# A change to a kernel

A Trainium2 kernel in raw Bass. Each change is traced through the code before it is run; then its result is given, and at the end why.

## The inputs

The reference program's inputs, by name, type and shape:

~~~text
x: float32 [16, 256, 512]
ctx_1024: float32 [16, 256, 512]
g_xattn: float32 [1]
g_ffn: float32 [1]
L0_xattn_Wq: float32 [512, 512]
L0_xattn_Wkv: float32 [512, 1024]
L0_ffn_gate_w: float32 [512, 8]
L0_ffn_gate_b: float32 [8]
L0_ffn_w1: float32 [8, 512, 512]
L0_ffn_b1: float32 [8, 512]
L0_ffn_w2: float32 [8, 512, 512]
L0_ffn_b2: float32 [8, 512]
L0_ffn_w3: float32 [8, 512, 512]
L0_ffn_b3: float32 [8, 512]
~~~

## The kernel

This version passes the check below. Parts that the changes do not touch are left out, as marked.

~~~python
from contextlib import ExitStack
import numpy as np
import concourse.bass as bass
from concourse import mybir
F32 = mybir.dt.float32
F32R = mybir.dt.float32r
I32 = mybir.dt.int32
U32 = mybir.dt.uint32
BF16 = mybir.dt.bfloat16
ALU = mybir.AluOpType
ACT = mybir.ActivationFunctionType
AX_X = mybir.AxisListType.X
P = 128
B, S, D, E = 16, 256, 512, 8
TOK = B * S
TOPK = 2
DC = D // P
RC = S // P
TILE = 352
CHUNKS = [(a, min(P, TILE - a)) for a in range(0, TILE, P)]
TH = len(CHUNKS)
EXPERTS_OWN = (TH * D + DC * D + 3 * DC * TILE) * 4 + 224
TILES_MAX = -(-TOK // TILE)
NT_MIN = -(-TOK * TOPK // TILE)
NT = (TOK * TOPK + E * (TILE - 1)) // TILE
REGION = TILES_MAX * TILE
NSLOT = E * REGION
GLO = 32
EPS = 1e-5
SCALE = 1.0 / float(np.sqrt(D))
def need(eng, sem, value):
    if not isinstance(value, int) or value > 0:
        eng.wait_ge(sem, value)
def exists(m, count):
    return not isinstance(m, int) or 0 <= m < count
def pipeline(eng, body, first, loop_first, loop_end, end):
    assert (loop_end - loop_first) % 2 == 0
    for i in range(first, loop_first):
        body(i, i % 2)
    with eng.Fori(loop_first, loop_end - 1, 2) as i:
        body(i, loop_first % 2)
        body(i + 1, (loop_first + 1) % 2)
    for i in range(loop_end, end):
        body(i, i % 2)
BATCHES = (-1, 3, B - 3, B - 1)
AHEAD = 4
KNOWN = B - 4
EARLY = 8
NSEND = 2 + B - KNOWN - 1
assert EARLY <= (KNOWN * S * TOPK - E * (TILE - 1)) // TILE and EARLY >= AHEAD + 2
def tile_pipeline(eng, body, tiles):
    with eng.Fori(2, tiles - AHEAD) as j:
        body(j, AHEAD + 1)
    for left in range(AHEAD, 0, -1):
        body(tiles - left, left)
def has_tile(ahead, left):
    return ahead < left
def flamingo_block(nc, x, x_t, ctx_t, g_xattn, g_ffn, wq_t, wk_t, wv, gate_w, gate_b,
                   w1, w2, w3, b1, b2, b3, out, xn2_dram, slot_tok, slot_w):
    x_v = x.rearrange("b (c p) d -> b p c d", p=P)
    out_v = out.rearrange("b (c p) d -> b p c d", p=P)
    xn2_v = xn2_dram.rearrange("(b c p) d -> b p c d", c=RC, p=P)
    slot_pair = nc.dram_tensor("slot_pair", (NSLOT, 2), U32).ap()
    w_dram = [w1, w2, w3]
    b_dram = [b1, b2, b3]
    with ExitStack() as ctx:
        def sem(name):
            return ctx.enter_context(nc.semaphore(name))
        def alloc(stack, name, shape, dt):
            return stack.enter_context(nc.sbuf_tensor(name, shape, dt))
        ident = alloc(ctx, "ident", [P, P], F32)
# ... lines 72 to 74 left out
        tg_ffn = alloc(ctx, "tg_ffn", [P, 1], F32)
        g_raw = alloc(ctx, "g_raw", [P, 2], F32)
        wq_mean = alloc(ctx, "wq_mean", [P, DC, 2], F32)
# ... lines 78 to 84 left out
        tokall = alloc(ctx, "tokall", [P, B * RC], U32)
        base = alloc(ctx, "base", [P, RC, E], F32)
# ... lines 87 to 91 left out
        v_sum = alloc(ctx, "v_sum", [P, E, DC], F32)
# ... lines 93 to 197 left out
            h_hi, h_lo = [h_hi0, h_hi1], [h_lo0, h_lo1]
            w_hi, w_lo = [w_hi0, w_hi1, w_hi2], [w_lo0, w_lo1, w_lo2]
        with ExitStack() as ph:
            vs = alloc(ph, "vs", [P, E, DC], F32)
            vs_part = alloc(ph, "vs_part", [P, 2, E, DC], BF16)
            vs_rest = alloc(ph, "vs_rest", [P, E, DC], F32)
            v3 = alloc(ph, "v3", [P, DC, 3, E], F32)
            v_rows = alloc(ph, "v_rows", [P, 2, D], F32)
            v24 = alloc(ph, "v24", [3 * E, D], BF16)
        bank = [ctx.enter_context(nc.psum_tensor(f"bank{n}", [P, 512], F32)) for n in range(8)]
        bS = bank[0]
# ... lines 209 to 212 left out
        bA = [bank[3], bank[4], bank[5], bank[6]]
        def layer_banks(n, m):
            first = {(0, 0): (0, 1, 2, 3), (0, 1): (4, 5, 6, 2), (1, 0): (2, 3, 0, 1)}
            own = (0, 1, 2, 3) if n == 1 else (4, 5, 6, 7)
            return [bank[b] for b in (first.get((n, m), own) if isinstance(m, int) else own)]
        def row_banks(m):
            first = {0: (1, 2, 0), 1: (4, 5, 6), 2: (3, 0, 1)}
            return [bank[b] for b in (first.get(m, (0, 1, 2)) if isinstance(m, int) else (0, 1, 2))]
        def gate_banks(m):
            return [bank[0], bank[1]] if isinstance(m, int) and m == B - 1 else bG
        R_LOGIT = bR[0:E, 0:S]
        R_LOGIT_LOW = bR[GLO:GLO + E, 0:S]
        R_IND = bR[0:3 * E, 0:S]
        R_PROB = bR[:, 256:256 + RC * E]
        R_RANK = bR[:, 288:288 + RC * E]
        R_TOT = bR[:, 304:304 + RC * E]
        s_iota = sem("s_iota")
        s_pool_const = sem("s_pool_const")
        s_conv = sem("s_conv")
        s_zero = sem("s_zero")
# ... lines 233 to 236 left out
        s_wk_in = [sem(f"s_wk_in{n}") for n in range(DC)]
        s_wv_in = sem("s_wv_in")
        s_wq_hi, s_wk_hi, s_wv_hi, s_gw_hi = sem("s_wq_hi"), sem("s_wk_hi"), sem("s_wv_hi"), sem("s_gw_hi")
        s_wq_lo, s_wk_lo, s_wv_lo, s_gw_lo = sem("s_wq_lo"), sem("s_wk_lo"), sem("s_wv_lo"), sem("s_gw_lo")
        a_mm, a_his, a_los = sem("a_mm"), sem("a_his"), sem("a_los")
        x_in, c_in = sem("x_in"), sem("c_in")
        ln1_stat, ln1_small, xt_in = sem("ln1_stat"), sem("ln1_small"), sem("xt_in")
        s_gw_zero = sem("s_gw_zero")
        s_wq_sum, s_wq_mean, s_wq_c = sem("s_wq_sum"), sem("s_wq_mean"), sem("s_wq_c")
        ln2_stat, ln2_small, xn2_ready = sem("ln2_stat"), sem("ln2_small"), sem("xn2_ready")
        c_his, c_los = sem("c_his"), sem("c_los")
        xt_his, xt_los = sem("xt_his"), sem("xt_los")
        qa_done, qa_his, qa_los = sem("qa_done"), sem("qa_his"), sem("qa_los")
# ... lines 250 to 265 left out
        l_done = [sem(f"l_done{n}") for n in range(3)]
        relu_done = [sem(f"relu_done{n}") for n in range(2)]
        h_his = [sem(f"h_his{n}") for n in range(2)]
        h_los = [sem(f"h_los{n}") for n in range(2)]
        bn_step, gate_step = sem("bn_step"), sem("gate_step")
        tail_small, wsum_step, part_done = sem("tail_small"), sem("wsum_step"), sem("part_done")
        v_step, vt_done, v24_ready = sem("v_step"), sem("vt_done"), sem("v24_ready")
        o_done, out_sent = sem("o_done"), sem("out_sent")
        res_dve, res_copied, res_pool = sem("res_dve"), sem("res_copied"), sem("res_pool")
        NTOP, NSTEP = 10, 9
        NEARLY, NTAB = 15, 20
        waited = {name: sem(f"waited_{name}") for name in ("sp", "act", "pool", "dve", "pe")}
        def buf(m, parity):
            return m - KNOWN + 1 if isinstance(m, int) and m > KNOWN else parity
        def sends_by_end(n):
            return sum(1 for m in range(B) if buf(m, m % 2) == n)
        def wait_alone(eng, name):
            eng.sem_inc(waited[name], 1)
        def tiles_in_use(eng):
            eng.wait_ge(table_step, NTAB)
            return eng.value_load(extra[0:1, 0:1], min_val=0, max_val=NT - NT_MIN) + NT_MIN
        block = ctx.enter_context(nc.Block())
        @block.sync
        def _(sp):
            for n in range(DC):
                sp.dma_start(wq_raw[:, n], wq_t[:, n]).then_inc(s_wq_in[n], 16)
                sp.dma_start(wk_raw[:, n], wk_t[:, n]).then_inc(s_wk_in[n], 16)
            sp.dma_start(xt_raw[:], x_t[0]).then_inc(xt_in, 16)
            sp.dma_start(g_raw[:, 0:1], g_xattn.rearrange("(a n) -> a n", a=1).broadcast_to([P, 1])).then_inc(s_small, 16)
            sp.dma_start(g_raw[:, 1:2], g_ffn.rearrange("(a n) -> a n", a=1).broadcast_to([P, 1])).then_inc(s_small, 16)
            sp.dma_start(gw_raw[:], gate_w).then_inc(s_small, 16)
            sp.dma_start(gb[:], gate_b.rearrange("(e n) -> e n", n=1)).then_inc(s_small, 16)
            sp.dma_start(x_all[:, 0], x_v[0]).then_inc(x_in, 16)
            sp.dma_start(wv_raw[:], wv).then_inc(s_wv_in, 16)
            sp.wait_ge(s_zero, 1)
            zero_rows = slot_pair.rearrange("(h p n) a -> h p (n a)", h=2, p=P)
            for n in range(2):
# ... lines 303 to 305 left out
                sp.dma_start(xn2_v[bass.ds(m, 1)].rearrange("a p c d -> p a c d"),
                             xn2[:].rearrange("p (a c) d -> p a c d", a=1)).then_inc(xn2_out, 16)
            def batch(b, parity):
                if exists(b + 1, B):
                    need(sp, c_los, b + 1)
                    sp.dma_start(c_raw[:], ctx_t[b + 1] if isinstance(b, int) else
                                 ctx_t[bass.ds(b + 1, 1)].rearrange("a p c s -> (a p) c s")).then_inc(c_in, 16)
# ... lines 313 to 387 left out
            def tile(j, left):
                if has_tile(1, left):
                    load_w(2, j + 1)
                    load_b(1, j + 1)
                if has_tile(2, left):
                    load_w(1, j + 2)
                    load_b(0, j + 2)
                if has_tile(3, left):
                    load_w(0, j + 3)
                if has_tile(1, left):
                    load_b(2, j + 1)
                    load_wb(j + 1)
                if has_tile(4, left):
                    load_idx(j + 4)
# ... lines 402 to 405 left out
                sp.wait_ge(pair_sent[n], 16 * RC * TOPK * sends_by_end(n))
            tile_pipeline(sp, tile, tiles)
            for b in range(B):
                sp.wait_ge(res_dve, RC * (b + 1) - (b + 1) // 2)
                if b % 2 == 1:
                    sp.wait_ge(res_pool, (b + 1) // 2)
                sp.dma_start(out_v[b], x_all[:, b]).then_inc(out_sent, 16)
            sp.wait_ge(out_sent, 16 * B)
        @block.gpsimd
        def _(pool):
# ... lines 416 to 426 left out
            pool.iota(iota_i[:], pattern=[[1, E]], base=0, channel_multiplier=0).then_inc(s_iota, 1)
            pool.iota(ebase_i[:], pattern=[[REGION, E]], base=0, channel_multiplier=0).then_inc(s_iota, 1)
            pool.iota(jidx_i[:], pattern=[[1, NT]], base=0, channel_multiplier=0).then_inc(s_iota, 1)
            pool.iota(tokall[:], pattern=[[P, B * RC]], base=0, channel_multiplier=1).then_inc(s_iota, 1)
            pool.wait_ge(s_pool_const, 5)
            def inverse_deviation(mv, rn, done, m):
                wait_alone(pool, "pool")
                pool.tensor_scalar(rn[:, 0, :], mv[:, :, 1], EPS, None, ALU.add).then_inc(done, 1)
                pool.wait_ge(done, 4 * m + 1)
                pool.tensor_tensor(rn[:, 1, :], rn[:, 0, :], mhalf[:], ALU.pow).then_inc(done, 1)
                pool.wait_ge(done, 4 * m + 2)
                wait_alone(pool, "pool")
# ... lines 439 to 454 left out
            def send_pairs(m, parity):
                k = buf(m, parity)
                need(pool, slot_step, NSTEP * (m + 1))
                if isinstance(m, int) and m == 0:
                    pool.wait_ge(s_zero_dma, 32)
                wait_alone(pool, "pool")
                for n in range(RC * TOPK):
                    pool.indirect_dma_start(slot_pair, bass.IndirectOffsetOnAxis(ap=slot_u[:, k, n:n + 1], axis=0),
                                            pair[:, k, n], None).then_inc(pair_sent[k], 16)
# ... lines 464 to 492 left out
                    pool.wait_ge(h_his[n], 2 * m + k + 1)
                    pool.tensor_tensor(h_lo[n][:, 2 * k:2 * k + 2], h[:, 2 * k:2 * k + 2],
                                       h_hi[n][:, 2 * k:2 * k + 2].bitcast(F32), ALU.subtract).then_inc(h_los[n], 1)
            pipeline(pool, batch, *BATCHES)
            gather(1)
            send_pairs(B - 3, (B - 3) % 2)
            norm2_scale(B - 1)
# ... lines 500 to 509 left out
            def tile(j, left):
                if has_tile(0, left):
                    h_low(1, j)
                if has_tile(1, left):
                    h_low(0, j + 1)
                if has_tile(3, left):
                    gather(j + 3)
            tiles = tiles_in_use(pool)
            pool.wait_ge(xn2_out, 16 * B)
            tile_pipeline(pool, tile, tiles)
            for n in range(3, B * RC, 4):
                pool.wait_ge(res_copied, n // 4 + 1)
                row = x_all[:, n // RC, n % RC]
                pool.tensor_tensor(row, v_rows[:, (n // 4) % 2], row, ALU.add).then_inc(res_pool, 1)
        @block.scalar
        def _(act):
# ... lines 526 to 531 left out
            def xt_high(m):
                act.wait_ge(xt_in, 16 * (m + 1))
                need(act, qa_done, 2 * m)
                act.activation(xt_hi[:], xt_raw[:], ACT.Copy).then_inc(xt_his, 1)
            def v_high(m):
                need(act, pv_done, 2 * m)
                for k in range(RC):
                    need(act, v_done, 2 * m + k + 1)
                    act.activation(v_hi[:, k], bV[k][:], ACT.Copy).then_inc(v_his, 1)
            def context_high(m):
                need(act, c_in, 16 * (m + 1))
                need(act, v_done, 2 * m)
                act.activation(c_hi[:], c_raw[:], ACT.Copy).then_inc(c_his, 1)
            def pt_high(m):
                need(act, tp_done, m + 1)
                act.activation(pt_hi[:], bS[:].rearrange("p (c s) -> p c s", c=RC), ACT.Copy).then_inc(pt_his, 1)
# ... lines 548 to 552 left out
                                   ACT.Copy).then_inc(gt_his, 1)
            def qa_high(m):
                need(act, sc_done, m)
                for k in range(2):
                    need(act, qa_done, 2 * m + k + 1)
                    act.activation(qa_hi[:, 2 * k:2 * k + 2], bQ[k][:].rearrange("p (c s) -> p c s", c=2),
                                   ACT.Copy).then_inc(qa_his, 1)
# ... lines 560 to 563 left out
            def norm2(m):
                need(act, ln2_small, 4 * (m + 1))
                need(act, tg_done, 2 * m)
                need(act, xn2_out, 16 * m)
                for c in range(RC):
                    act.activation(xn2[:, c], x_all[:, bass.ds(m, 1), c].rearrange("p a d -> p (a d)"),
                                   ACT.Identity, bias=rn2[:, 3, c:c + 1], scale=rn2[:, 1, c:c + 1]
                                   ).then_inc(xn2_ready, 1)
            def batch(b, parity):
# ... lines 573 to 575 left out
                    norm2(b - 1)
                if exists(b, B):
                    v_high(b)
                if exists(b + 1, B):
                    context_high(b + 1)
                if exists(b, B):
                    pt_high(b)
# ... lines 583 to 589 left out
                    xt_high(b + 2)
            for n in range(DC):
                act.wait_ge(s_wq_mean, n + 1)
                act.activation(wq_raw[:, n], wq_raw[:, n], ACT.Identity, bias=wq_mean[:, n, 1:2]).then_inc(s_wq_c, 1)
                act.wait_ge(s_wq_c, n + 1)
                act.activation(wq_hi[:, n], wq_raw[:, n], ACT.Copy).then_inc(s_wq_hi, 1)
            xt_high(0)
            act.wait_ge(s_wv_in, 16)
            act.activation(wv_hi[:], wv_raw[:], ACT.Copy).then_inc(s_wv_hi, 1)
            for n in range(DC):
                act.wait_ge(a_mm, n + 1)
                act.activation(a_hi[:, n], bA[n][:], ACT.Copy).then_inc(a_his, 1)
            act.wait_ge(s_small, 64)
            act.activation(tg_attn[:], g_raw[:, 0:1], ACT.Tanh).then_inc(s_tanh, 1)
            act.activation(tg_ffn[:], g_raw[:, 1:2], ACT.Tanh).then_inc(s_tanh, 1)
            act.wait_ge(s_gw_zero, 1)
# ... lines 606 to 624 left out
            def et_high(m):
                need(act, l_done[0], 2 * m)
                for c, (a, n) in enumerate(CHUNKS):
                    act.wait_ge(te_done, TH * m + c + 1)
                    act.activation(et_hi[:, :, a:a + n], row_banks(m)[c][:, 0:DC * n].rearrange("p (c s) -> p c s", c=DC),
                                   ACT.Copy).then_inc(et_his, 1)
# ... lines 631 to 653 left out
            def tile(j, left):
                if has_tile(0, left):
                    split_w(2, j)
                    relu(1, j)
                if has_tile(1, left):
                    split_w(1, j + 1)
                    relu(0, j + 1)
                if has_tile(2, left):
                    split_w(0, j + 2)
                    et_high(j + 2)
            tile(1, AHEAD + 1)
            tile_pipeline(act, tile, tiles_in_use(act))
            for n in range(3, B * RC, 4):
                act.wait_ge(o_done, n + 1)
                need(act, res_pool, n // 4 - 1)
                act.activation(v_rows[:, (n // 4) % 2], bank[n % 8][:], ACT.Copy).then_inc(res_copied, 1)
        @block.vector
        def _(dve):
# ... lines 672 to 690 left out
            def low(dst, src, hi, done):
                dve.tensor_tensor(dst, src, hi.bitcast(F32), ALU.subtract).then_inc(done, 1)
            def two(bk):
                return bk[:].rearrange("p (c s) -> p c s", c=2)
# ... lines 695 to 704 left out
                stats(m, st1, mv1, ln1_stat, bn_before(m, True))
            def xt_low(m):
                need(dve, xt_his, m + 1)
                low(xt_lo[:], xt_raw[:], xt_hi[:], xt_los)
            def v_pt_low(m):
                for k in range(RC):
                    need(dve, v_his, 2 * m + k + 1)
                    low(v_lo[:, k], bV[k][:], v_hi[:, k], v_los)
                need(dve, pt_his, m + 1)
                low(pt_lo[:], two(bS), pt_hi[:], pt_los)
# ... lines 715 to 738 left out
                                ).then_inc(slot_step, 1)
                dve.tensor_copy(both[:, :, :, 1].bitcast(F32), top[:, :, 0:TOPK]).then_inc(slot_step, 1)
            def qa_low(m):
                for k in range(2):
                    need(dve, qa_his, 2 * m + k + 1)
                    low(qa_lo[:, 2 * k:2 * k + 2], two(bQ[k]), qa_hi[:, 2 * k:2 * k + 2], qa_los)
            def gate_softmax(m):
# ... lines 746 to 863 left out
            def bn_before(m, first_norm):
                if first_norm:
                    seconds = m - 1 if not isinstance(m, int) else max(0, m - 1)
                    return RC * (m + seconds)
                firsts = m + 2 if not isinstance(m, int) else min(B, m + 2)
                return RC * (m + firsts)
            def wq_minus_mean(n):
                dve.wait_ge(s_wq_in[n], 16)
                dve.tensor_reduce(wq_mean[:, n, 0:1], wq_raw[:, n], AX_X, ALU.add).then_inc(s_wq_sum, 1)
                dve.wait_ge(s_wq_sum, n + 1)
                dve.tensor_scalar(wq_mean[:, n, 1:2], wq_mean[:, n, 0:1], -1.0 / D, None, ALU.mult).then_inc(s_wq_mean, 1)
            wq_minus_mean(0)
            for n in range(DC):
                dve.wait_ge(s_wk_in[n], 16)
                dve.tensor_copy(wk_hi[:, n], wk_raw[:, n]).then_inc(s_wk_hi, 1)
                dve.wait_ge(s_wk_hi, n + 1)
                low(wk_lo[:, n], wk_raw[:, n], wk_hi[:, n], s_wk_lo)
                dve.wait_ge(s_wq_hi, n + 1)
                low(wq_lo[:, n], wq_raw[:, n], wq_hi[:, n], s_wq_lo)
                if n + 1 < DC:
                    wq_minus_mean(n + 1)
            xt_low(0)
            for n in range(DC):
                dve.wait_ge(a_his, n + 1)
# ... lines 888 to 894 left out
            def w_low(n, m):
                dve.wait_ge(w_his[n], m + 1)
                low(w_lo[n][:], w_raw[n][:], w_hi[n][:], w_los[n])
# ... lines 898 to 904 left out
            def et_low(m):
                for c, (a, n) in enumerate(CHUNKS):
                    dve.wait_ge(et_his, TH * m + c + 1)
                    low(et_lo[:, :, a:a + n], row_banks(m)[c][:, 0:DC * n].rearrange("p (c s) -> p c s", c=DC),
                        et_hi[:, :, a:a + n], et_los)
            def weighted_sum(m):
                dve.wait_ge(b_in[2], 16 * (m + 1))
                dve.wait_ge(wb_in, 16 * (m + 1))
                dve.tensor_scalar(nb3[:], bias[2][:], -1.0, None, ALU.mult).then_inc(wsum_step, 1)
                dve.tensor_reduce(wsum[:], wb[:, :, 1], AX_X, ALU.add).then_inc(wsum_step, 1)
                dve.wait_ge(wsum_step, 2 * m + 2)
                for oc in range(DC):
                    if oc % 2 == 0:
                        dve.wait_ge(l_done[2], 2 * m + oc // 2 + 1)
                    z = layer_banks(2, m)[oc][:, 0:TILE]
                    dve.scalar_tensor_tensor(out=z, in0=z, scalar=nb3[:, oc:oc + 1], in1=wb[:, :, 1],
                                             op0=ALU.max, op1=ALU.mult,
                                             accum_out=acc[:, oc:oc + 1]).then_inc(tail_small, 1)
                    dve.wait_ge(tail_small, DC * m + oc + 1)
                need(dve, v_acc, 2 * m)
                dve.scalar_tensor_tensor(out=part[:], in0=bias[2][:], scalar=wsum[:, 0:1], in1=acc[:],
                                         op0=ALU.mult, op1=ALU.add).then_inc(part_done, 1)
                dve.wait_ge(part_done, m + 1)
                dve.tensor_tensor(v_add[:], part[:].unsqueeze(1).broadcast_to([P, E, DC]),
                                  tile_onehot[:, :, bass.ds(m, 1)].broadcast_to([P, E, DC]), ALU.mult
                                  ).then_inc(v_acc, 1)
                dve.wait_ge(v_acc, 2 * m + 1)
                dve.tensor_tensor(v_sum[:], v_sum[:], v_add[:], ALU.add).then_inc(v_acc, 1)
# ... lines 933 to 966 left out
            def tile(j, left):
                if has_tile(0, left):
                    w_low(2, j)
                    h_high(1, j)
                if has_tile(1, left):
                    w_low(1, j + 1)
                    h_high(0, j + 1)
                if has_tile(2, left):
                    w_low(0, j + 2)
                    et_low(j + 2)
                if has_tile(0, left):
                    weighted_sum(j)
            tiles = tiles_in_use(dve)
            tile_pipeline(dve, tile, tiles)
            vstep = [1]
            def vlink(ins):
                vstep[0] += 1
                ins.then_inc(v_step, 1)
                dve.wait_ge(v_step, vstep[0])
            dve.wait_ge(v_acc, 2 * tiles)
            vlink(dve.tensor_scalar(vs[:], v_sum[:], tg_ffn[:, 0:1], None, ALU.mult))
            vlink(dve.tensor_copy(vs_part[:, 0], vs[:]))
            vlink(dve.tensor_tensor(vs_rest[:], vs[:], vs_part[:, 0], ALU.subtract))
            dve.tensor_copy(v3[:, :, 0], vs_part[:, 0].rearrange("p e c -> p c e")).then_inc(v_step, 1)
            vstep[0] += 1
            vlink(dve.tensor_copy(vs_part[:, 1], vs_rest[:]))
            dve.tensor_copy(v3[:, :, 1], vs_part[:, 1].rearrange("p e c -> p c e")).then_inc(v_step, 1)
            vstep[0] += 1
            vlink(dve.tensor_tensor(v3[:, :, 2], vs_rest[:].rearrange("p e c -> p c e"),
                                    vs_part[:, 1].rearrange("p e c -> p c e"), ALU.subtract))
            dve.wait_ge(vt_done, 1)
            dve.tensor_copy(v24[:], bank[0][0:3 * E, :]).then_inc(v24_ready, 1)
            for n in range(B * RC):
                if n % 4 != 3:
                    dve.wait_ge(o_done, n + 1)
                    row = x_all[:, n // RC, n % RC]
                    dve.tensor_tensor(row, bank[n % 8][:], row, ALU.add).then_inc(res_dve, 1)
        @block.tensor
        def _(pe):
# ... lines 1006 to 1014 left out
            def cols(hi, lo, a, width):
                return ([hi[:, c, a:a + width] for c in range(hi.shape[1])],
                        [lo[:, c, a:a + width] for c in range(lo.shape[1])])
            def transpose_rows(src, banks, done):
                for dc in range(DC):
                    for c in range(RC):
                        last = pe.transpose(banks[dc // 2][:, (dc % 2) * S + c * P:(dc % 2) * S + (c + 1) * P],
                                            src[:, c, dc * P:(dc + 1) * P], ident[:])
                    if dc % 2 == 1:
                        last.then_inc(done, 1)
            for c in range(DC):
                pe.wait_ge(s_wq_lo, c + 1)
                pe.wait_ge(s_wk_lo, c + 1)
                for n in range(DC):
                    rows = slice(n * P, (n + 1) * P)
                    pe.matmul(bA[n][:], wq_hi[:, c, rows], wk_hi[:, c], start=(c == 0), stop=False)
                    pe.matmul(bA[n][:], wq_hi[:, c, rows], wk_lo[:, c], start=False, stop=False)
                    last = pe.matmul(bA[n][:], wq_lo[:, c, rows], wk_hi[:, c], start=False, stop=(c == DC - 1))
                    if c == DC - 1:
                        last.then_inc(a_mm, 1)
            pe.wait_ge(s_pool_const, 5)
            pe.wait_ge(a_los, DC)
            def scores(m):
                need(pe, qa_los, 2 * (m + 1))
                need(pe, c_los, m + 1)
                need(pe, pt_los, m)
                for c in range(RC):
                    split_product(bS[:, c * S:(c + 1) * S], cols(qa_hi, qa_lo, c * P, P), cols(c_hi, c_lo, 0, S),
                                  sc_done if c == RC - 1 else None)
# ... lines 1044 to 1070 left out
                transpose_rows(xn2, gate_banks(m), tg_done)
            def x_times_a(m):
                need(pe, xt_los, m + 1)
                need(pe, qa_los, 2 * m)
                for n in range(DC):
                    split_product(bQ[n // 2][:, (n % 2) * S:(n % 2 + 1) * S], cols(a_hi, a_lo, n * P, P),
                                  cols(xt_hi, xt_lo, 0, S), qa_done if n % 2 == 1 else None)
# ... lines 1078 to 1153 left out
            def layer3_half(m, k):
                need(pe, w_los[2], m + 1)
                need(pe, h_los[1], 2 * (m + 1))
                need(pe, relu_done[0], DC * (m + 1) + (3 if k == 0 and isinstance(m, int) and m == 0 else 2 + 2 * k))
                if isinstance(m, int) and m == 0 and k == 1:
                    need(pe, slot_step, NSTEP * (B - 1) + 4)
                layer_half(2, m, k)
            def layer3_by_parts(m):
                need(pe, w_los[2], m + 1)
                need(pe, part_done, m)
                for i in range(DC):
                    if i % 2 == 0:
                        need(pe, h_los[1], 2 * m + i // 2 + 1)
                    for oc in range(DC):
                        z = layer_banks(2, m)[oc][:, 0:TILE]
                        rows = slice(oc * P, (oc + 1) * P)
                        pe.matmul(z, w_hi[2][:, i, rows], h_hi[1][:, i], start=(i == 0), stop=False)
                        pe.matmul(z, w_hi[2][:, i, rows], h_lo[1][:, i], start=False, stop=False)
                        last = pe.matmul(z, w_lo[2][:, i, rows], h_hi[1][:, i], start=False, stop=(i == DC - 1))
                        if i == DC - 1 and oc % 2 == 1:
                            last.then_inc(l_done[2], 1)
            def row_transposes(m, chunks=range(TH)):
                need(pe, gathered, 16 * TH * (m + 1))
                for c in chunks:
# ... lines 1178 to 1219 left out
            def tile(j, left):
                if has_tile(0, left):
                    layer2_half(j, 0, left)
                    layer2_half(j, 1, left)
                if has_tile(1, left):
                    layer1_half(j + 1, 0)
                    layer1_half(j + 1, 1)
                if has_tile(2, left):
                    row_transposes(j + 2)
                if left == 1:
                    layer3_by_parts(j)
                else:
                    layer3_half(j, 0)
                    layer3_half(j, 1)
            tile(1, AHEAD + 1)
            tile_pipeline(pe, tile, tiles_in_use(pe))
            pe.wait_ge(v_step, 1 + 7)
            for c in range(DC):
                last = pe.transpose(bank[0][0:3 * E, c * P:(c + 1) * P],
                                    v3[:, c].rearrange("p r e -> p (r e)"), ident[:])
            last.then_inc(vt_done, 1)
            pe.wait_ge(v24_ready, 1)
            for n in range(B * RC):
                if n >= 8 and n % 4 == 3:
                    pe.wait_ge(res_copied, (n - 8) // 4 + 1)
                elif n >= 8:
                    pe.wait_ge(res_dve, n - 7 - (n - 7) // 4)
                pe.matmul(bank[n % 8][:], ind24[:, n * P:(n + 1) * P], v24[:], start=True, stop=True
                          ).then_inc(o_done, 1)
def _chunks(a):
    lead = a.shape[:-2]
    a = a.reshape(*lead, a.shape[-2] // P, P, a.shape[-1])
    return np.ascontiguousarray(np.swapaxes(a, -3, -2))
def kernel(x, ctx_1024, g_xattn, g_ffn, L0_xattn_Wq, L0_xattn_Wkv, L0_ffn_gate_w, L0_ffn_gate_b,
# ... lines 1254 to 1276 left out
    args = [nc.dram_tensor(f"in_{k}", a.shape, F32, kind="ExternalInput").ap() for k, a in arrays.items()]
    out = nc.dram_tensor("out", (B, S, D), F32, kind="ExternalOutput").ap()
    xn2_dram = nc.dram_tensor("xn2_dram", (TOK, D), F32).ap()
    slot_tok = nc.dram_tensor("slot_tok", (NSLOT, 1), U32).ap()
    slot_w = nc.dram_tensor("slot_w", (NSLOT, 1), F32).ap()
# ... lines 1282 to 1285 left out
~~~

## The check

Each version is built for the chip and then run in the instruction-level simulator with its race detector on. The run must end, and the outputs must be finite and agree with the reference within bounds. A version can fail by a data race, a semaphore race, a deadlock, NaN or inf, wrong values, a read of memory that it has not written, or a refusal by the build. The simulator fills memory that was never written with NaN and refuses most reads of bytes that still belong to an earlier tile.

## Change 1, to the kernel above

~~~diff
--- before.py
+++ after.py
@@ -42,6 +42,7 @@
         body(i + 1, (loop_first + 1) % 2)
     for i in range(loop_end, end):
         body(i, i % 2)
+WARM = 14
 BATCHES = (-1, 3, B - 3, B - 1)
 AHEAD = 4
 KNOWN = B - 4
@@ -57,9 +58,9 @@
     return ahead < left
 def flamingo_block(nc, x, x_t, ctx_t, g_xattn, g_ffn, wq_t, wk_t, wv, gate_w, gate_b,
                    w1, w2, w3, b1, b2, b3, out, xn2_dram, slot_tok, slot_w):
-    x_v = x.rearrange("b (c p) d -> b p c d", p=P)
-    out_v = out.rearrange("b (c p) d -> b p c d", p=P)
-    xn2_v = xn2_dram.rearrange("(b c p) d -> b p c d", c=RC, p=P)
+    x_v = x.rearrange("b (p c) d -> b p c d", p=P)
+    out_v = out.rearrange("b (p c) d -> b p c d", p=P)
+    xn2_v = xn2_dram.rearrange("(b p c) d -> b p c d", c=RC, p=P)
     slot_pair = nc.dram_tensor("slot_pair", (NSLOT, 2), U32).ap()
     w_dram = [w1, w2, w3]
     b_dram = [b1, b2, b3]
@@ -198,10 +199,9 @@
             h_hi, h_lo = [h_hi0, h_hi1], [h_lo0, h_lo1]
             w_hi, w_lo = [w_hi0, w_hi1, w_hi2], [w_lo0, w_lo1, w_lo2]
         with ExitStack() as ph:
-            vs = alloc(ph, "vs", [P, E, DC], F32)
-            vs_part = alloc(ph, "vs_part", [P, 2, E, DC], BF16)
-            vs_rest = alloc(ph, "vs_rest", [P, E, DC], F32)
-            v3 = alloc(ph, "v3", [P, DC, 3, E], F32)
+            ident_half = alloc(ph, "ident_half", [P, P], BF16)
+            vs_rest = alloc(ph, "vs_rest", [P, DC, E], F32)
+            v3 = alloc(ph, "v3", [P, DC, 3, E], BF16)
             v_rows = alloc(ph, "v_rows", [P, 2, D], F32)
             v24 = alloc(ph, "v24", [3 * E, D], BF16)
         bank = [ctx.enter_context(nc.psum_tensor(f"bank{n}", [P, 512], F32)) for n in range(8)]
@@ -218,6 +218,7 @@
         def row_banks(m):
             first = {0: (1, 2, 0), 1: (4, 5, 6), 2: (3, 0, 1)}
             return [bank[b] for b in (first.get(m, (0, 1, 2)) if isinstance(m, int) else (0, 1, 2))]
+        first_qa = [bank[0], bank[1], bank[2], bank[7]]
         def gate_banks(m):
             return [bank[0], bank[1]] if isinstance(m, int) and m == B - 1 else bG
         R_LOGIT = bR[0:E, 0:S]
@@ -242,7 +243,7 @@
         x_in, c_in = sem("x_in"), sem("c_in")
         ln1_stat, ln1_small, xt_in = sem("ln1_stat"), sem("ln1_small"), sem("xt_in")
         s_gw_zero = sem("s_gw_zero")
-        s_wq_sum, s_wq_mean, s_wq_c = sem("s_wq_sum"), sem("s_wq_mean"), sem("s_wq_c")
+        s_wq_sum, s_wq_mean = sem("s_wq_sum"), sem("s_wq_mean")
         ln2_stat, ln2_small, xn2_ready = sem("ln2_stat"), sem("ln2_small"), sem("xn2_ready")
         c_his, c_los = sem("c_his"), sem("c_los")
         xt_his, xt_los = sem("xt_his"), sem("xt_los")
@@ -270,6 +271,7 @@
         bn_step, gate_step = sem("bn_step"), sem("gate_step")
         tail_small, wsum_step, part_done = sem("tail_small"), sem("wsum_step"), sem("part_done")
         v_step, vt_done, v24_ready = sem("v_step"), sem("vt_done"), sem("v24_ready")
+        last_done, ident_ready = sem("last_done"), sem("ident_ready")
         o_done, out_sent = sem("o_done"), sem("out_sent")
         res_dve, res_copied, res_pool = sem("res_dve"), sem("res_copied"), sem("res_pool")
         NTOP, NSTEP = 10, 9
@@ -279,11 +281,21 @@
             return m - KNOWN + 1 if isinstance(m, int) and m > KNOWN else parity
         def sends_by_end(n):
             return sum(1 for m in range(B) if buf(m, m % 2) == n)
+        def by_pool(n):
+            return n >= 8 and n % 4 == 3
+        def pool_rows(n):
+            return sum(1 for i in range(n) if by_pool(i))
+        def dve_rows(n):
+            return n - pool_rows(n)
         def wait_alone(eng, name):
             eng.sem_inc(waited[name], 1)
         def tiles_in_use(eng):
             eng.wait_ge(table_step, NTAB)
             return eng.value_load(extra[0:1, 0:1], min_val=0, max_val=NT - NT_MIN) + NT_MIN
+        def by_token(t):
+            return t[:].rearrange("p k (q c) -> p k c q", c=RC)
+        def by_row(t):
+            return t[:].rearrange("p k (c q) -> p k c q", c=RC)
         block = ctx.enter_context(nc.Block())
         @block.sync
         def _(sp):
@@ -291,12 +303,13 @@
                 sp.dma_start(wq_raw[:, n], wq_t[:, n]).then_inc(s_wq_in[n], 16)
                 sp.dma_start(wk_raw[:, n], wk_t[:, n]).then_inc(s_wk_in[n], 16)
             sp.dma_start(xt_raw[:], x_t[0]).then_inc(xt_in, 16)
+            sp.dma_start(c_raw[:], ctx_t[0]).then_inc(c_in, 16)
+            sp.dma_start(wv_raw[:], wv).then_inc(s_wv_in, 16)
             sp.dma_start(g_raw[:, 0:1], g_xattn.rearrange("(a n) -> a n", a=1).broadcast_to([P, 1])).then_inc(s_small, 16)
             sp.dma_start(g_raw[:, 1:2], g_ffn.rearrange("(a n) -> a n", a=1).broadcast_to([P, 1])).then_inc(s_small, 16)
             sp.dma_start(gw_raw[:], gate_w).then_inc(s_small, 16)
             sp.dma_start(gb[:], gate_b.rearrange("(e n) -> e n", n=1)).then_inc(s_small, 16)
             sp.dma_start(x_all[:, 0], x_v[0]).then_inc(x_in, 16)
-            sp.dma_start(wv_raw[:], wv).then_inc(s_wv_in, 16)
             sp.wait_ge(s_zero, 1)
             zero_rows = slot_pair.rearrange("(h p n) a -> h p (n a)", h=2, p=P)
             for n in range(2):
@@ -306,7 +319,7 @@
                 sp.dma_start(xn2_v[bass.ds(m, 1)].rearrange("a p c d -> p a c d"),
                              xn2[:].rearrange("p (a c) d -> p a c d", a=1)).then_inc(xn2_out, 16)
             def batch(b, parity):
-                if exists(b + 1, B):
+                if exists(b + 1, B) and not (isinstance(b, int) and b + 1 == 0):
                     need(sp, c_los, b + 1)
                     sp.dma_start(c_raw[:], ctx_t[b + 1] if isinstance(b, int) else
                                  ctx_t[bass.ds(b + 1, 1)].rearrange("a p c s -> (a p) c s")).then_inc(c_in, 16)
@@ -406,9 +419,8 @@
                 sp.wait_ge(pair_sent[n], 16 * RC * TOPK * sends_by_end(n))
             tile_pipeline(sp, tile, tiles)
             for b in range(B):
-                sp.wait_ge(res_dve, RC * (b + 1) - (b + 1) // 2)
-                if b % 2 == 1:
-                    sp.wait_ge(res_pool, (b + 1) // 2)
+                sp.wait_ge(res_dve, dve_rows(RC * (b + 1)))
+                need(sp, res_pool, pool_rows(RC * (b + 1)))
                 sp.dma_start(out_v[b], x_all[:, b]).then_inc(out_sent, 16)
             sp.wait_ge(out_sent, 16 * B)
         @block.gpsimd
@@ -427,7 +439,7 @@
             pool.iota(iota_i[:], pattern=[[1, E]], base=0, channel_multiplier=0).then_inc(s_iota, 1)
             pool.iota(ebase_i[:], pattern=[[REGION, E]], base=0, channel_multiplier=0).then_inc(s_iota, 1)
             pool.iota(jidx_i[:], pattern=[[1, NT]], base=0, channel_multiplier=0).then_inc(s_iota, 1)
-            pool.iota(tokall[:], pattern=[[P, B * RC]], base=0, channel_multiplier=1).then_inc(s_iota, 1)
+            pool.iota(tokall[:].rearrange("p (b c) -> p b c", c=RC), pattern=[[S, B], [1, RC]], base=0, channel_multiplier=RC).then_inc(s_iota, 1)
             pool.wait_ge(s_pool_const, 5)
             def inverse_deviation(mv, rn, done, m):
                 wait_alone(pool, "pool")
@@ -493,6 +505,10 @@
                     pool.wait_ge(h_his[n], 2 * m + k + 1)
                     pool.tensor_tensor(h_lo[n][:, 2 * k:2 * k + 2], h[:, 2 * k:2 * k + 2],
                                        h_hi[n][:, 2 * k:2 * k + 2].bitcast(F32), ALU.subtract).then_inc(h_los[n], 1)
+            for n in range(DC):
+                pool.wait_ge(s_wk_hi, n + 1)
+                pool.tensor_tensor(wk_lo[:, n], wk_raw[:, n], wk_hi[:, n].bitcast(F32), ALU.subtract
+                                   ).then_inc(s_wk_lo, 1)
             pipeline(pool, batch, *BATCHES)
             gather(1)
             send_pairs(B - 3, (B - 3) % 2)
@@ -517,8 +533,8 @@
             tiles = tiles_in_use(pool)
             pool.wait_ge(xn2_out, 16 * B)
             tile_pipeline(pool, tile, tiles)
-            for n in range(3, B * RC, 4):
-                pool.wait_ge(res_copied, n // 4 + 1)
+            for n in filter(by_pool, range(B * RC)):
+                pool.wait_ge(res_copied, pool_rows(n + 1))
                 row = x_all[:, n // RC, n % RC]
                 pool.tensor_tensor(row, v_rows[:, (n // 4) % 2], row, ALU.add).then_inc(res_pool, 1)
         @block.scalar
@@ -532,7 +548,7 @@
             def xt_high(m):
                 act.wait_ge(xt_in, 16 * (m + 1))
                 need(act, qa_done, 2 * m)
-                act.activation(xt_hi[:], xt_raw[:], ACT.Copy).then_inc(xt_his, 1)
+                act.activation(by_row(xt_hi), by_token(xt_raw), ACT.Copy).then_inc(xt_his, 1)
             def v_high(m):
                 need(act, pv_done, 2 * m)
                 for k in range(RC):
@@ -553,6 +569,13 @@
                                    ACT.Copy).then_inc(gt_his, 1)
             def qa_high(m):
                 need(act, sc_done, m)
+                if isinstance(m, int) and m == 0:
+                    for n in range(DC):
+                        act.wait_ge(qa_done, n // 2 + 1)
+                        copied = act.activation(qa_hi[:, n], first_qa[n][:, 0:S], ACT.Copy)
+                        if n % 2 == 1:
+                            copied.then_inc(qa_his, 1)
+                    return
                 for k in range(2):
                     need(act, qa_done, 2 * m + k + 1)
                     act.activation(qa_hi[:, 2 * k:2 * k + 2], bQ[k][:].rearrange("p (c s) -> p c s", c=2),
@@ -576,7 +599,7 @@
                     norm2(b - 1)
                 if exists(b, B):
                     v_high(b)
-                if exists(b + 1, B):
+                if exists(b + 1, B) and not (isinstance(b, int) and b == BATCHES[0]):
                     context_high(b + 1)
                 if exists(b, B):
                     pt_high(b)
@@ -590,15 +613,16 @@
                     xt_high(b + 2)
             for n in range(DC):
                 act.wait_ge(s_wq_mean, n + 1)
-                act.activation(wq_raw[:, n], wq_raw[:, n], ACT.Identity, bias=wq_mean[:, n, 1:2]).then_inc(s_wq_c, 1)
-                act.wait_ge(s_wq_c, n + 1)
-                act.activation(wq_hi[:, n], wq_raw[:, n], ACT.Copy).then_inc(s_wq_hi, 1)
+                act.activation(wq_hi[:, n], wq_raw[:, n], ACT.Identity, bias=wq_mean[:, n, 1:2]).then_inc(s_wq_hi, 1)
+                act.wait_ge(s_wk_in[n], 16)
+                act.activation(wk_hi[:, n], wk_raw[:, n], ACT.Copy).then_inc(s_wk_hi, 1)
             xt_high(0)
-            act.wait_ge(s_wv_in, 16)
-            act.activation(wv_hi[:], wv_raw[:], ACT.Copy).then_inc(s_wv_hi, 1)
+            context_high(0)
             for n in range(DC):
                 act.wait_ge(a_mm, n + 1)
                 act.activation(a_hi[:, n], bA[n][:], ACT.Copy).then_inc(a_his, 1)
+            act.wait_ge(s_wv_in, 16)
+            act.activation(wv_hi[:], wv_raw[:], ACT.Copy).then_inc(s_wv_hi, 1)
             act.wait_ge(s_small, 64)
             act.activation(tg_attn[:], g_raw[:, 0:1], ACT.Tanh).then_inc(s_tanh, 1)
             act.activation(tg_ffn[:], g_raw[:, 1:2], ACT.Tanh).then_inc(s_tanh, 1)
@@ -663,9 +687,11 @@
                     et_high(j + 2)
             tile(1, AHEAD + 1)
             tile_pipeline(act, tile, tiles_in_use(act))
-            for n in range(3, B * RC, 4):
+            act.wait_ge(vt_done, 1)
+            act.activation(v24[:, D // 2:], bank[0][0:3 * E, D // 2:], ACT.Copy).then_inc(v24_ready, 1)
+            for n in filter(by_pool, range(B * RC)):
                 act.wait_ge(o_done, n + 1)
-                need(act, res_pool, n // 4 - 1)
+                need(act, res_pool, pool_rows(n) - 1)
                 act.activation(v_rows[:, (n // 4) % 2], bank[n % 8][:], ACT.Copy).then_inc(res_copied, 1)
         @block.vector
         def _(dve):
@@ -705,7 +731,7 @@
                 stats(m, st1, mv1, ln1_stat, bn_before(m, True))
             def xt_low(m):
                 need(dve, xt_his, m + 1)
-                low(xt_lo[:], xt_raw[:], xt_hi[:], xt_los)
+                low(by_row(xt_lo), by_token(xt_raw), by_row(xt_hi), xt_los)
             def v_pt_low(m):
                 for k in range(RC):
                     need(dve, v_his, 2 * m + k + 1)
@@ -739,6 +765,13 @@
                                 ).then_inc(slot_step, 1)
                 dve.tensor_copy(both[:, :, :, 1].bitcast(F32), top[:, :, 0:TOPK]).then_inc(slot_step, 1)
             def qa_low(m):
+                if isinstance(m, int) and m == 0:
+                    for n in range(DC):
+                        dve.wait_ge(qa_his, n // 2 + 1)
+                        rest = dve.tensor_tensor(qa_lo[:, n], first_qa[n][:, 0:S], qa_hi[:, n].bitcast(F32), ALU.subtract)
+                        if n % 2 == 1:
+                            rest.then_inc(qa_los, 1)
+                    return
                 for k in range(2):
                     need(dve, qa_his, 2 * m + k + 1)
                     low(qa_lo[:, 2 * k:2 * k + 2], two(bQ[k]), qa_hi[:, 2 * k:2 * k + 2], qa_los)
@@ -872,16 +905,12 @@
                 dve.tensor_reduce(wq_mean[:, n, 0:1], wq_raw[:, n], AX_X, ALU.add).then_inc(s_wq_sum, 1)
                 dve.wait_ge(s_wq_sum, n + 1)
                 dve.tensor_scalar(wq_mean[:, n, 1:2], wq_mean[:, n, 0:1], -1.0 / D, None, ALU.mult).then_inc(s_wq_mean, 1)
-            wq_minus_mean(0)
             for n in range(DC):
-                dve.wait_ge(s_wk_in[n], 16)
-                dve.tensor_copy(wk_hi[:, n], wk_raw[:, n]).then_inc(s_wk_hi, 1)
-                dve.wait_ge(s_wk_hi, n + 1)
-                low(wk_lo[:, n], wk_raw[:, n], wk_hi[:, n], s_wk_lo)
+                wq_minus_mean(n)
                 dve.wait_ge(s_wq_hi, n + 1)
-                low(wq_lo[:, n], wq_raw[:, n], wq_hi[:, n], s_wq_lo)
-                if n + 1 < DC:
-                    wq_minus_mean(n + 1)
+                dve.scalar_tensor_tensor(out=wq_lo[:, n], in0=wq_raw[:, n], scalar=wq_mean[:, n, 1:2],
+                                         in1=wq_hi[:, n].bitcast(F32), op0=ALU.add, op1=ALU.subtract
+                                         ).then_inc(s_wq_lo, 1)
             xt_low(0)
             for n in range(DC):
                 dve.wait_ge(a_his, n + 1)
@@ -907,14 +936,16 @@
                     dve.wait_ge(et_his, TH * m + c + 1)
                     low(et_lo[:, :, a:a + n], row_banks(m)[c][:, 0:DC * n].rearrange("p (c s) -> p c s", c=DC),
                         et_hi[:, :, a:a + n], et_los)
-            def weighted_sum(m):
+            def weighted_sum(m, last=False):
                 dve.wait_ge(b_in[2], 16 * (m + 1))
                 dve.wait_ge(wb_in, 16 * (m + 1))
                 dve.tensor_scalar(nb3[:], bias[2][:], -1.0, None, ALU.mult).then_inc(wsum_step, 1)
                 dve.tensor_reduce(wsum[:], wb[:, :, 1], AX_X, ALU.add).then_inc(wsum_step, 1)
                 dve.wait_ge(wsum_step, 2 * m + 2)
                 for oc in range(DC):
-                    if oc % 2 == 0:
+                    if last:
+                        dve.wait_ge(last_done, oc + 1)
+                    elif oc % 2 == 0:
                         dve.wait_ge(l_done[2], 2 * m + oc // 2 + 1)
                     z = layer_banks(2, m)[oc][:, 0:TILE]
                     dve.scalar_tensor_tensor(out=z, in0=z, scalar=nb3[:, oc:oc + 1], in1=wb[:, :, 1],
@@ -974,30 +1005,26 @@
                 if has_tile(2, left):
                     w_low(0, j + 2)
                     et_low(j + 2)
+                if left == 1:
+                    dve.tensor_copy(ident_half[:], ident[:]).then_inc(ident_ready, 1)
                 if has_tile(0, left):
-                    weighted_sum(j)
+                    weighted_sum(j, last=(left == 1))
             tiles = tiles_in_use(dve)
             tile_pipeline(dve, tile, tiles)
-            vstep = [1]
-            def vlink(ins):
-                vstep[0] += 1
-                ins.then_inc(v_step, 1)
-                dve.wait_ge(v_step, vstep[0])
+            v_all = v_sum[:].rearrange("p e c -> p c e")
             dve.wait_ge(v_acc, 2 * tiles)
-            vlink(dve.tensor_scalar(vs[:], v_sum[:], tg_ffn[:, 0:1], None, ALU.mult))
-            vlink(dve.tensor_copy(vs_part[:, 0], vs[:]))
-            vlink(dve.tensor_tensor(vs_rest[:], vs[:], vs_part[:, 0], ALU.subtract))
-            dve.tensor_copy(v3[:, :, 0], vs_part[:, 0].rearrange("p e c -> p c e")).then_inc(v_step, 1)
-            vstep[0] += 1
-            vlink(dve.tensor_copy(vs_part[:, 1], vs_rest[:]))
-            dve.tensor_copy(v3[:, :, 1], vs_part[:, 1].rearrange("p e c -> p c e")).then_inc(v_step, 1)
-            vstep[0] += 1
-            vlink(dve.tensor_tensor(v3[:, :, 2], vs_rest[:].rearrange("p e c -> p c e"),
-                                    vs_part[:, 1].rearrange("p e c -> p c e"), ALU.subtract))
+            dve.tensor_scalar(v3[:, :, 0], v_all, tg_ffn[:, 0:1], None, ALU.mult).then_inc(v_step, 1)
+            dve.wait_ge(v_step, 2)
+            dve.scalar_tensor_tensor(out=vs_rest[:], in0=v_all, scalar=tg_ffn[:, 0:1], in1=v3[:, :, 0],
+                                     op0=ALU.mult, op1=ALU.subtract).then_inc(v_step, 1)
+            dve.wait_ge(v_step, 3)
+            dve.tensor_copy(v3[:, :, 1], vs_rest[:]).then_inc(v_step, 1)
+            dve.wait_ge(v_step, 4)
+            dve.tensor_tensor(v3[:, :, 2], vs_rest[:], v3[:, :, 1], ALU.subtract).then_inc(v_step, 1)
             dve.wait_ge(vt_done, 1)
-            dve.tensor_copy(v24[:], bank[0][0:3 * E, :]).then_inc(v24_ready, 1)
+            dve.tensor_copy(v24[:, 0:D // 2], bank[0][0:3 * E, 0:D // 2]).then_inc(v24_ready, 1)
             for n in range(B * RC):
-                if n % 4 != 3:
+                if not by_pool(n):
                     dve.wait_ge(o_done, n + 1)
                     row = x_all[:, n // RC, n % RC]
                     dve.tensor_tensor(row, bank[n % 8][:], row, ALU.add).then_inc(res_dve, 1)
@@ -1022,18 +1049,24 @@
                                             src[:, c, dc * P:(dc + 1) * P], ident[:])
                     if dc % 2 == 1:
                         last.then_inc(done, 1)
+            pe.wait_ge(s_zero, 1)
+            still = zeros[:].bitcast(BF16)
+            for n in range(WARM):
+                pe.matmul(bS[:], still[:, 0:P], still[:, 0:512], start=True, stop=True)
             for c in range(DC):
+                pe.wait_ge(s_wq_hi, c + 1)
+                pe.wait_ge(s_wk_hi, c + 1)
+                for n in range(DC):
+                    pe.matmul(bA[n][:], wq_hi[:, c, n * P:(n + 1) * P], wk_hi[:, c], start=(c == 0), stop=False)
                 pe.wait_ge(s_wq_lo, c + 1)
                 pe.wait_ge(s_wk_lo, c + 1)
                 for n in range(DC):
                     rows = slice(n * P, (n + 1) * P)
-                    pe.matmul(bA[n][:], wq_hi[:, c, rows], wk_hi[:, c], start=(c == 0), stop=False)
                     pe.matmul(bA[n][:], wq_hi[:, c, rows], wk_lo[:, c], start=False, stop=False)
                     last = pe.matmul(bA[n][:], wq_lo[:, c, rows], wk_hi[:, c], start=False, stop=(c == DC - 1))
                     if c == DC - 1:
                         last.then_inc(a_mm, 1)
             pe.wait_ge(s_pool_const, 5)
-            pe.wait_ge(a_los, DC)
             def scores(m):
                 need(pe, qa_los, 2 * (m + 1))
                 need(pe, c_los, m + 1)
@@ -1071,6 +1104,18 @@
                 transpose_rows(xn2, gate_banks(m), tg_done)
             def x_times_a(m):
                 need(pe, xt_los, m + 1)
+                if isinstance(m, int) and m == 0:
+                    for c in range(DC):
+                        pe.wait_ge(a_los, c + 1)
+                        for n in range(DC):
+                            rows = slice(n * P, (n + 1) * P)
+                            out = first_qa[n][:, 0:S]
+                            pe.matmul(out, a_hi[:, c, rows], xt_hi[:, c], start=(c == 0), stop=False)
+                            pe.matmul(out, a_hi[:, c, rows], xt_lo[:, c], start=False, stop=False)
+                            last = pe.matmul(out, a_lo[:, c, rows], xt_hi[:, c], start=False, stop=(c == DC - 1))
+                            if c == DC - 1 and n % 2 == 1:
+                                last.then_inc(qa_done, 1)
+                    return
                 need(pe, qa_los, 2 * m)
                 for n in range(DC):
                     split_product(bQ[n // 2][:, (n % 2) * S:(n % 2 + 1) * S], cols(a_hi, a_lo, n * P, P),
@@ -1161,17 +1206,17 @@
             def layer3_by_parts(m):
                 need(pe, w_los[2], m + 1)
                 need(pe, part_done, m)
-                for i in range(DC):
-                    if i % 2 == 0:
-                        need(pe, h_los[1], 2 * m + i // 2 + 1)
+                for k in range(2):
+                    need(pe, h_los[1], 2 * m + k + 1)
                     for oc in range(DC):
                         z = layer_banks(2, m)[oc][:, 0:TILE]
                         rows = slice(oc * P, (oc + 1) * P)
-                        pe.matmul(z, w_hi[2][:, i, rows], h_hi[1][:, i], start=(i == 0), stop=False)
-                        pe.matmul(z, w_hi[2][:, i, rows], h_lo[1][:, i], start=False, stop=False)
-                        last = pe.matmul(z, w_lo[2][:, i, rows], h_hi[1][:, i], start=False, stop=(i == DC - 1))
-                        if i == DC - 1 and oc % 2 == 1:
-                            last.then_inc(l_done[2], 1)
+                        for i in range(2 * k, 2 * k + 2):
+                            pe.matmul(z, w_hi[2][:, i, rows], h_hi[1][:, i], start=(i == 0), stop=False)
+                            pe.matmul(z, w_hi[2][:, i, rows], h_lo[1][:, i], start=False, stop=False)
+                            last = pe.matmul(z, w_lo[2][:, i, rows], h_hi[1][:, i], start=False, stop=(i == DC - 1))
+                        if k == 1:
+                            last.then_inc(last_done, 1)
             def row_transposes(m, chunks=range(TH)):
                 need(pe, gathered, 16 * TH * (m + 1))
                 for c in chunks:
@@ -1233,17 +1278,18 @@
                     layer3_half(j, 1)
             tile(1, AHEAD + 1)
             tile_pipeline(pe, tile, tiles_in_use(pe))
-            pe.wait_ge(v_step, 1 + 7)
+            pe.wait_ge(ident_ready, 1)
+            pe.wait_ge(v_step, 1 + 4)
             for c in range(DC):
-                last = pe.transpose(bank[0][0:3 * E, c * P:(c + 1) * P],
-                                    v3[:, c].rearrange("p r e -> p (r e)"), ident[:])
+                last = pe.matmul(bank[0][0:3 * E, c * P:(c + 1) * P],
+                                 v3[:, c].rearrange("p r e -> p (r e)"), ident_half[:], start=True, stop=True)
             last.then_inc(vt_done, 1)
-            pe.wait_ge(v24_ready, 1)
+            pe.wait_ge(v24_ready, 2)
             for n in range(B * RC):
-                if n >= 8 and n % 4 == 3:
-                    pe.wait_ge(res_copied, (n - 8) // 4 + 1)
+                if n >= 8 and by_pool(n - 8):
+                    pe.wait_ge(res_copied, pool_rows(n - 7))
                 elif n >= 8:
-                    pe.wait_ge(res_dve, n - 7 - (n - 7) // 4)
+                    pe.wait_ge(res_dve, dve_rows(n - 7))
                 pe.matmul(bank[n % 8][:], ind24[:, n * P:(n + 1) * P], v24[:], start=True, stop=True
                           ).then_inc(o_done, 1)
 def _chunks(a):
~~~

### Trace

1. The hunks in order.
- `WARM = 14`.
- `x_v`, `out_v`, `xn2_v` go from `(c p)` to `(p c)`.
- The tail phase loses `vs` and `vs_part` and gains `ident_half`; `v3` becomes BF16.
- `first_qa` = banks 0, 1, 2, 7.
- `s_wq_c` goes; `last_done` and `ident_ready` come.
- New helpers `by_pool`, `pool_rows`, `dve_rows`, `by_token`, `by_row`.
- SP loads `c_raw` and `wv` early and skips context 0 in `batch(-1)`; its output waits are recounted.
- `tokall` iota changes.
- Pool takes `wk_lo`, ACT takes `wk_hi`.
- `xt_hi`/`xt_lo` are written permuted.
- Batch 0's `qa` has its own path on ACT, DVE and PE.
- ACT runs `context_high(0)` in setup.
- DVE forms `wq_lo` directly.
- The last tile's `weighted_sum` waits on `last_done`.
- The tail's split of v is rewritten, with `v24` copied by ACT and DVE.
- PE gets warm matmuls, reordered A matmuls, a reordered last layer 3, and new bank waits.

2. Token order. `x_all[p, b, c]` now holds token 256b + 2p + c. `tokall` gives S·b + c + RC·p, the same number. `by_token` reads `xt_raw` column 2q + c and `by_row` writes column 128c + q, so row chunk c of the transposed x matches `x_all`. Token rows of `xn2_dram` stay indexed by token, and `out_v` matches `x_v`. Is context order involved? No, keys are summed over. Views have three free dims (4, 2, 128), and `low` bitcasts the permuted view of `xt_hi` element for element. Consistent.

3. Early context. SP's first `c_raw` load gives c_in 16; `batch(-1)` skips it, and batch 0 loads context 1 after `need(sp, c_los, 1)`. ACT calls `context_high(0)` once, skipped for `b == BATCHES[0]`. In the loop b is a register, so neither skip applies. Counts hold. The old load of context 0 also had no wait on the setup buffers (`c_los` 0), so the destination `c_raw` was already free then. `c_hi` is now written before a_mm; its placement is left out and gives no fault that can be shown.

4. Setup on wq/wk. DVE: reduce, s_wq_sum, scalar, s_wq_mean = n+1. ACT waits it, writes `wq_hi`, then waits `s_wk_in[n]` and writes `wk_hi`. DVE waits s_wq_hi n+1, and that increment follows ACT's wait on the mean, so its own `wq_mean` read is ordered without `s_wq_c`. `(raw + mean) - hi` equals the former low part. Pool waits s_wk_hi n+1 and writes `wk_lo` from SBUF only. Cycle? DVE waits ACT, ACT waits DVE's earlier mean and a DMA, Pool waits ACT: none.

5. A matmuls. For c = 0 the four hi·hi products start banks 3 to 6, and the two low products add. Each bank has its own group, so a start clears no other bank's bits. a_mm rises once per n at c = 3. ACT reads bank 3 while PE may write bank 4: different banks.

6. Warm matmuls read `zeros` after s_zero 1. Is it wide enough? REGION = 12·352 = 4224, NSLOT = 33792, and one half over 128 partitions is 264 words. If `zeros` has that row (its allocation is left out), the BF16 view is 528 ≥ 512 columns. Bank 0 is never read from these, and the later group starts afresh on the same engine.

7. Removed `pe.wait_ge(a_los, DC)`. `x_times_a(0)` waits a_los 1 to 4 as it goes and writes banks 0, 1, 2, 7, none of them in `bA`. Work PE issues after it is behind all four. Whether a value product precedes it lies in left-out `batch`; ACT's `v_high(b)` sits in batch b while the first batch is −1, which agrees with values coming later.

8. Batch-0 `qa`. qa_done rises at n = 1 and n = 3 on c = 3; ACT waits n//2 + 1, i.e. 1, 1, 2, 2. The copy of n = 0 carries no increment; the n = 1 copy does. Can DVE read `qa_hi[:, 0]` too soon? The Trainium skill gives ScalarE and VectorE queues as strict FIFO; that is queue order, and the visibility of an earlier write through a later one's increment is not spelled out for them. The increment is on the n = 1 copy, behind the n = 0 copy in the same queue, so likely only a detector wanting a direct signal would object. The same holds for `qa_lo` toward PE. ACT and DVE work on different banks: DVE on 0/1 after qa_his 1, ACT on 2/7. `scores(0)` writes bank 0 only after qa_los 2. A residual risk remains.

9. Last tile. In `layer3_by_parts` k = 0 runs i = 0, 1 over all four banks and k = 1 adds i = 2, 3. `last_done` takes 1 to 4 and DVE waits oc+1. PE then writes another bank than DVE handles. `l_done[2]` lacks its last two counts; the printed reader was `weighted_sum`, now on `last_done`. DVE's new branch is `left == 1`, matching PE's.

10. `ident_half` is written while the last tile is still in work, yet belongs to the tail phase. Which bytes does it share? Allocations of the experts phase are left out. It is the first allocation of its phase, 256 bytes. If the first experts buffer is the gathered rows, they are dead: DVE's last `et_low` waited et_his, behind te_done. If it is a live weight it would be a race. No printed line decides.

11. Tail chain. v_step starts from 1 and goes 2, 3, 4, 5; PE waits 1 + 4. Each DVE read of a just-written tile has its wait (2, 3, 4). The matmul of BF16 `v3[:, c]` (24 columns) with the BF16 identity gives [24, 128] in FP32, exact. v_all·tg minus its BF16 part gives the same remainder as before.

12. `v24`. After vt_done 1, DVE reads `bank[0][0:24, 0:256]` and ACT reads columns 256 to 511, with nothing ordering them. The Trainium skill's PSUM page says a ScalarE read against a VectorE read in one bank and quadrant raises PSUM_COLLISION on silicon, disjoint columns included. So on the chip this is a fault. In the check, both are reads and the bytes are disjoint, so a detector of conflicting accesses sees no write; one that counts bank sharing by reads would reject it. Writes to `v24` are disjoint, and PE waits v24_ready 2.

13. Residual rows. Pool rows are 11, 15, …, 31 (six). PE at n = 11 waits dve_rows(4) = 4; at n = 19, pool_rows(12) = 1; at n = 31, pool_rows(24) = 4, covering row 23. ACT at n = 11 needs −1 (no wait), at 19 needs res_pool 1 before reusing `v_rows[0]`. Pool waits 1 to 6. SP at b = 5 waits dve_rows(12) = 11 and pool_rows(12) = 1; at b = 15, 26 and 6. All are met.

14. Weighing. Counts, layout and numerics close. The riskiest access is the shared read of bank 0 in step 12, a read against a read, followed by the early `ident_half` write and the unsignalled copies of step 8. None is shown to fail as a conflicting access; the wait `v24_ready, 2` protects the next write of that bank. A pass is the likelier forecast, with a race the first alternative.

Verdict before the run: it passes the check (chance of passing: 66 in 100).

### Result

The version failed with a data race.

~~~text
PsumBankConflict: PSUM bank conflict (core 0): Activation READ(bank0) and the earlier DVE READ(bank0) both use PSUM bank 0, partitions 0-31, and nothing orders them: the earlier instruction is DVE instruction #1276 and engine Activation is only synchronized with DVE instructions through #1275.
Prior Instruction I-4500 : DVE TensorCopy wait:S[vt_done]>=1 out=[dt.bfloat16@v24_set:[[512, 24], [1, 256]]] in=[dt.float32@bank0_set:[[512, 24], [1, 256]]]  update:S[v24_ready]++1
Current Instruction I-2943 : ACT Activation wait:S[vt_done]>=1 out=[dt.bfloat16@v24_set+256:[[512, 24], [1, 256]]] in=[dt.float32@bank0_set+256:[[512, 24], [1, 256]], 0, 1, 0] func=ActivationFunctionType.Copy  update:S[v24_ready]++1
~~~

## Trying a fix

Step 12 found this: the current Activation READ is ACT's copy (I-2943), the earlier one DVE's `tensor_copy` (#1276), both released by `vt_done`. Either order or separate banks would do; bank 1 for columns 256 to 511 keeps the two copies independent.

~~~diff
--- before.py
+++ after.py
@@ -689,5 +689,5 @@
             tile_pipeline(act, tile, tiles_in_use(act))
             act.wait_ge(vt_done, 1)
-            act.activation(v24[:, D // 2:], bank[0][0:3 * E, D // 2:], ACT.Copy).then_inc(v24_ready, 1)
+            act.activation(v24[:, D // 2:], bank[1][0:3 * E, D // 2:], ACT.Copy).then_inc(v24_ready, 1)
             for n in filter(by_pool, range(B * RC)):
                 act.wait_ge(o_done, n + 1)
@@ -1282,5 +1282,5 @@
             pe.wait_ge(v_step, 1 + 4)
             for c in range(DC):
-                last = pe.matmul(bank[0][0:3 * E, c * P:(c + 1) * P],
+                last = pe.matmul(bank[c // 2][0:3 * E, c * P:(c + 1) * P],
                                  v3[:, c].rearrange("p r e -> p (r e)"), ident_half[:], start=True, stop=True)
             last.then_inc(vt_done, 1)
~~~

Products c = 0, 1 stay in bank 0 for DVE; c = 2, 3 go to bank 1 for ACT, so the reads share no bank. `vt_done` still follows all four, and `v24_ready, 2` guards both banks before the residual rows. The new risk is an older reader of bank 1; layer 2 uses banks 0 to 3 alike, and layer 3's wait on `h_los[1]` likely covers its readers. A fault in the later residual rows could still show. Chance of passing: 87 in 100.

The patched version passed the check.

The run confirms the cure: ACT's and DVE's reads share no bank, and the check passes; the patched version was not run on a chip. No wait is added, so nothing orders the two copies against each other and the split of `v24` stays. It gives up nothing of the change, but bank 1 now also has to be free of earlier readers; the forecast's "likely covers its readers" rests on left-out lines. The two hunks were tested only together.

## Why change 1 failed

The deciding rule is on the Trainium skill's PSUM page, and the check applies it: two engines may not access one bank and quadrant at once, two reads and disjoint columns included. On a chip, overlapping reads of this kind mostly return wrong data as well.

Before the change a single DVE copy, `dve.tensor_copy(v24[:], bank[0][0:3 * E, :])`, read all 512 columns, so no second engine read the bank at that point.

The trace in hindsight. Step 12 found the exact pair and recalled the rule, then set it aside for the check: "a detector of conflicting accesses sees no write". It named the alternative, a detector that counts bank sharing by reads, and that is the one that fired. Both lines wait on `vt_done` alone, so the missing order was plain from the printed code. Step 14 then leaned on `v24_ready, 2`, which orders PE's later writes after the two reads, not the reads against each other. Its "None is shown to fail as a conflicting access" is false of that pair.

Step 8 left a risk over the copies that carry no increment, and step 10 over the early `ident_half` write. The patched version keeps both and passes, so the check accepts them.

Step 13's counts stand: six Pool rows, 26 DVE rows.

To carry over. When two of TensorE, ScalarE and VectorE access PSUM, as in a copy split between two engines, check that the accesses lie in different banks (or quadrants) or that a semaphore orders them; disjoint columns and read-only access do not help.
